# A change to a kernel

A Trainium2 kernel in raw Bass. Each change is traced through the code before it is run; then its result is given, and at the end why.

## The reference

~~~python
import numpy as np
import jax
import jax.numpy as jnp
def _softmax(x, axis=-1):
    return jax.nn.softmax(x, axis=axis)
def _gelu(x):
    return jax.nn.gelu(x, approximate=True)
def _silu(x):
    return jax.nn.silu(x)
def _sigmoid(x):
    return jax.nn.sigmoid(x)
def _layernorm(x, axis=-1, eps=1e-05):
    m = jnp.mean(x, axis=axis, keepdims=True)
    v = jnp.var(x, axis=axis, keepdims=True)
    return (x - m) / jnp.sqrt(v + eps)
def _scatter_add(tgt, idx, src, axis=0):
    return tgt.at[idx].add(src)
def _segment_sum(src, seg, n):
    return jax.ops.segment_sum(src, seg, n)
kernel_name = 'mk_adj_preln_d1_adj_r2_899471'
def setup_inputs(seed: int=0):
    np.random.seed(seed)
    _w = jnp.asarray
    def _rec_inputs():
        import jax
        import jax.numpy as jnp
        _gk = jax.random.key(seed)
        x = -0.0001071 + 1.001 * jax.random.normal(jax.random.fold_in(_gk, 1), (8, 1500, 64), jnp.float32)
        _a = jax.random.bernoulli(jax.random.fold_in(_gk, 2), 0.00266667, (8, 1500, 1500))
        _a = jnp.logical_or(_a, jnp.swapaxes(_a, -1, -2))
        _a = jnp.logical_or(_a, jnp.eye(1500, dtype=bool))
        _af = _a.astype(jnp.float32)
        adj = _af
        return (x, adj)
    x, adj = _rec_inputs()
    def _L0_gnn_setup():
        import jax, jax.numpy as jnp
        import numpy as np
        B, N, F = (2, 1500, 64)
        H, OUT, ATT = (4, 16, 16)
        DENSITY = 0.01
        key = jax.random.key(seed)
        ks = jax.random.split(key, 6)
        h = jax.random.normal(ks[0], (B, N, F), dtype=jnp.float32)
        a = (jax.random.uniform(ks[1], (B, N, N)) < DENSITY).astype(jnp.float32)
        glorot = lambda k, shape: jax.random.uniform(k, shape, jnp.float32, -1.0, 1.0) * jnp.sqrt(6.0 / (shape[-2] + shape[-1]))
        kernel = glorot(ks[2], (H, F, OUT))
        attention_kernel = glorot(ks[3], (H, F, ATT))
        attention_kernel_2 = glorot(ks[4], (H, F, ATT))
        bias = jax.random.normal(ks[5], (1, 1, H, OUT), dtype=jnp.float32) * 0.01
        return {'h': h, 'a': a, 'kernel': kernel, 'attention_kernel': attention_kernel, 'attention_kernel_2': attention_kernel_2, 'bias': bias}
    _L0_gnn_all = _L0_gnn_setup()
    _L0_gnn_in = {k: v for k, v in _L0_gnn_all.items() if k in ('kernel', 'attention_kernel', 'attention_kernel_2', 'bias')}
    del _L0_gnn_all
    return {'x': x, 'adj': adj, 'L0_gnn_kernel': _L0_gnn_in['kernel'], 'L0_gnn_attention_kernel': _L0_gnn_in['attention_kernel'], 'L0_gnn_attention_kernel_2': _L0_gnn_in['attention_kernel_2'], 'L0_gnn_bias': _L0_gnn_in['bias']}
def reference(x, adj, L0_gnn_kernel, L0_gnn_attention_kernel, L0_gnn_attention_kernel_2, L0_gnn_bias):
    import jax
    import jax.numpy as jnp
    def _L0_gnn_ref(h, a, kernel, attention_kernel, attention_kernel_2, bias):
        import jax, jax.numpy as jnp
        import numpy as np
        B, N, F = (2, 1500, 64)
        H, OUT, ATT = (4, 16, 16)
        DENSITY = 0.01
        feats = jnp.einsum('bnf,hfo->bhno', h, kernel)
        f_self = jnp.einsum('bnf,hfd->hbnd', h, attention_kernel)
        f_other = jnp.einsum('bnf,hfd->hbdn', h, attention_kernel_2)
        a_h = a[None]
        scores = jnp.einsum('hbnd,hbdm->hbnm', f_self, f_other)
        masked = a_h * scores
        masked = jnp.where(masked >= 0, masked, 0.2 * masked)
        masked = masked / jnp.sqrt(jnp.float32(ATT))
        masked = masked + jnp.where(a_h == 0, jnp.float32(-1000000000.0), jnp.float32(0.0))
        attn = jax.nn.softmax(masked, axis=-1)
        attn = attn * jnp.where(a_h == 0, jnp.float32(0.0), jnp.float32(1.0))
        attn = jnp.transpose(attn, (1, 0, 2, 3))
        node_features = jnp.einsum('bhnm,bhmo->bhno', attn, feats)
        node_features = node_features + jnp.transpose(bias, (0, 2, 1, 3))
        node_features = jax.nn.relu(node_features)
        node_features = jnp.transpose(node_features, (0, 2, 1, 3))
        return node_features.reshape(-1, N, H * OUT)
    h = jnp.maximum(_layernorm(x, axis=-1), 0.0)
    x = x + _L0_gnn_ref(h, adj, L0_gnn_kernel, L0_gnn_attention_kernel, L0_gnn_attention_kernel_2, L0_gnn_bias)
    return x
_drawn_inputs = setup_inputs
def setup_inputs(seed=0):
    import zlib
    import numpy as np
    out = dict(_drawn_inputs(seed))
    spreads = {}
    factors = {'L0_gnn_bias': 7.714}
    for name, (base, spread) in spreads.items():
        noise = np.random.default_rng([zlib.crc32(name.encode()), seed]).standard_normal(out[name].shape)
        drawn = base * np.exp(spread * noise) if base else spread * noise
        out[name] = jnp.asarray(drawn.astype(out[name].dtype))
    for name, factor in factors.items():
        out[name] = (out[name] * factor).astype(out[name].dtype)
    return out
~~~

## The kernel

This version passes the check below. Parts that the changes do not touch are left out, as marked.

~~~python
import numpy as np
B, N, F = 8, 1500, 64
H, D = 4, 16
P = 125
TILES = N // P
CHUNKS = 3
JT = TILES // CHUNKS
CN = JT * P
RING = 4
GROUPS = TILES // RING
UNITS = CHUNKS * TILES
PARTS = 6
KS = PARTS * D
SELF_PART = (0, 0, 0, 1, 1, 2)
OTHER_PART = (0, 1, 2, 0, 1, 0)
OC = D + 1
SLOPE = 0.2
EPS = 1e-5
BIG = float(2 ** 20)
TINY = 1e-30
SAFE = 192.0
BANK = 512
HEAD_STEPS = ("select", "adj", "leaky", "mask", "max", "negate", "keep", "recip", "scale")
TILE_STEPS = 1 + H * len(HEAD_STEPS) + 3
EARLY = 3
PLACED = 16 * 2 * PARTS
MASKED = 1e9
ACT_MASKS = (("steady", 0, 1), ("head", 0, 3), ("steady", 0, 3))
def gat_program(nc, x, adj, w_feat, w_self, w_other, bias, out):
    import concourse.bass as bass
    from concourse import mybir
    from contextlib import ExitStack
    f32, bf16, i32 = mybir.dt.float32, mybir.dt.bfloat16, mybir.dt.int32
    ALU, ACT, AX = mybir.AluOpType, mybir.ActivationFunctionType, mybir.AxisListType
    ds = bass.ds
    part_d = nc.dram_tensor("part_scratch", (2, H, D, 3, N), bf16, kind="Internal").ap()
# ... lines 37 to 40 left out
    with ctx:
        def sb(name, shape, dt):
            return ctx.enter_context(nc.sbuf_tensor(name, shape, dt))
        def pb(name, shape, dt):
            return ctx.enter_context(nc.psum_tensor(name, shape, dt))
        def sem(name):
            return ctx.enter_context(nc.semaphore(name))
        w_proj = sb("w_proj", [F, 2 * H * D], f32)
        w_f = sb("w_f", [F, H * D], f32)
        bias_bc = sb("bias_bc", [P, H * D], f32)
        ident_f = sb("ident_f", [128, 128], f32)
        ident_b = sb("ident_b", [128, 128], bf16)
        zeros = sb("zeros", [P, BANK], bf16)
        group_of = sb("group_of", [128, 32], bf16)
        half_neg = sb("half_neg", [P, TILES], f32)
# ... lines 56 to 67 left out
        part = sb("part", [128, 3, N], bf16)
        rest = sb("rest", [128, CN], f32)
        self_k = sb("self_k", [KS, 2, H, N], bf16)
        other_k = sb("other_k", [KS, 2, H, N], bf16)
        feats = sb("feats", [P, 2, TILES, H * OC], f32)
        norms = sb("norms", [96, B], f32)
        a_nat = sb("a_nat", [P, 2, JT, N], bf16)
        maskT = sb("maskT", [P, 2, TILES, CN], bf16)
        work = sb("work", [P, RING, H, CN], f32)
        ring_f = sb("ring_f", [P, RING, H, OC], f32)
        acc_sb = sb("acc_sb", [128, CN], f32)
        den = sb("den", [P, JT, H], f32)
        rec = sb("rec", [P, JT, H], f32)
        res = sb("res", [P, JT, H, D], f32)
        bank_a = pb("bank_a", [P, BANK], f32)
        banks_b = pb("banks_b", [P, H - 1, BANK], f32)
        tr_ps = pb("tr_ps", [P, JT, 256], bf16)
        acc_ps = pb("acc_ps", [128, BANK], f32)
        prep_ps = pb("prep_ps", [128, BANK], f32)
        o_ps = pb("o_ps", [P, JT, 128], f32)
# ... lines 88 to 100 left out
        g_other = self_k[0:F, :, :, :].rearrange("k s h n -> k (s h n)").bitcast(f32)[:, 0:N]
        g_head = self_k[0:F, :, :, :].rearrange("k s h n -> k (s h n)").bitcast(f32)[:, N:N + P]
        g_feats = feats[:, 0, :, :].rearrange("p m (h o) -> p m h o", h=H)
        g_banks = banks_b[:, :, 0:CN]
        self_f = self_k[:, :, :, :].rearrange("k s h n -> k (s h n)")
        other_f = other_k[:, :, :, :].rearrange("k s h n -> k (s h n)")
        a_nat_f = a_nat[:, :, :, :].rearrange("p s j n -> p (s j n)")
        maskT_f = maskT[:, :, :, :].rearrange("p s m n -> p (s m n)")
        feats_f = feats[:, :, :, :].rearrange("p s m c -> p (s m c)")
        const_loaded = sem("const_loaded")
        x_loaded = sem("x_loaded")
        const_made = sem("const_made")
        zero_made = sem("zero_made")
        adj_loaded = sem("adj_loaded")
# ... lines 115 to 119 left out
        split_g = sem("split_g")
        parts_out = sem("parts_out")
        parts_placed = sem("parts_placed")
        a_ready = sem("a_ready")
        b_ready = sem("b_ready")
        a_out = sem("a_out")
        b_out = sem("b_out")
        leaky = sem("leaky")
        probs = sem("probs")
        ring_ready = sem("ring_ready")
        unit_done = sem("unit_done")
        tr_made = sem("tr_made")
        tr_read = sem("tr_read")
        acc_read = sem("acc_read")
        o_made = sem("o_made")
        o_v = sem("o_v")
# ... lines 136 to 154 left out
        def U(b, c, m):
            return UNITS * b + TILES * c + m
        def K(b, c):
            return CHUNKS * b + c
        def HT(b, k):
            return 9 * b + 2 * k
        def PROJ(b, k):
            return 9 * b + 2 * k + 1
        def FEAT(b, k):
            return 9 * b + 6 + k
        def NORM(b):
            return 9 * b + 8
        def wait(eng, s, value):
            if isinstance(value, int) and value <= 0:
                return
            eng.wait_ge(s, value)
            if not isinstance(value, int) and (eng is nc.gpsimd or eng is nc.sync):
                eng.sem_inc(passed, 1)
        def read_mask(eng, t, k, m):
            to = maskT_f[:, ds((k % 2) * (TILES * CN) + CN * m, CN)].rearrange("p (j n) -> p j n", j=JT)
            wait(eng, tr_made, t + 1)
            if eng is nc.vector:
                ins = nc.vector.tensor_scalar(to, tr_ps[:, :, 0:P], -1.0, BIG, ALU.add, ALU.mult)
            else:
                ins = nc.scalar.activation(to, tr_ps[:, :, 0:P], ACT.Copy, bias=-BIG, scale=BIG)
            ins.then_inc(tr_read, 1)
        def by_flag(eng):
            eng.wait_ge(flag_made, 1)
            return eng.If(eng.value_load(flag[0:1, 0:1], min_val=0, max_val=1) == 1)
        def all_stored(eng):
            eng.wait_ge(stored, 16 * (B * CHUNKS + 1))
        def T(b, i):
            return TILES * b + i
        def VS(t, h, step):
            return TILE_STEPS * t + 1 + len(HEAD_STEPS) * h + HEAD_STEPS.index(step) + 1
        def norm_centre(eng, b):
            xb = x_sb[:, :, :, :].rearrange("p b i f -> p (b i f)")[:, ds(b * (TILES * F), TILES * F)]\
                .rearrange("p (i f) -> p i f", i=TILES)
            wait(eng, ln_v, 4 * b + 2)
            wait(eng, prep_made, HT(b - 1, 2) + 1)
            eng.tensor_tensor(centred[:, :, :], xb, mean[:, :].unsqueeze(2).to_broadcast([P, TILES, F]),
                              ALU.subtract).then_inc(ln_g, 1)
            wait(eng, ln_g, 4 * b + 1)
            eng.tensor_tensor(squared[:, :, :], centred[:, :, :], centred[:, :, :], ALU.mult).then_inc(ln_g, 1)
        def norm_rstd(b):
            wait(nc.gpsimd, ln_v, 4 * b + 4)
            nc.gpsimd.tensor_tensor(rstd[:, :], var_e[:, :], half_neg[:, :], ALU.pow).then_inc(ln_g, 1)
# ... lines 202 to 205 left out
        def split(eng, b, k):
            cols = slice(CN * k, CN * k + CN)
            if k == 0 and not isinstance(b, int):
                wait(eng, parts_out, 16 * (b - 1 + CHUNKS))
            wait(eng, prep_read, PROJ(b, k) + 1)
            n = 12 * b + 4 * k
            eng.tensor_copy(part[:, 0, cols], proj[:, cols]).then_inc(split_g, 1)
            wait(eng, split_g, n + 1)
            eng.tensor_tensor(rest[:, :], proj[:, cols], part[:, 0, cols], ALU.subtract).then_inc(split_g, 1)
            wait(eng, split_g, n + 2)
            eng.tensor_copy(part[:, 1, cols], rest[:, :]).then_inc(split_g, 1)
            wait(eng, split_g, n + 3)
            eng.tensor_tensor(part[:, 2, cols], rest[:, :], part[:, 1, cols], ALU.subtract).then_inc(split_g, 1)
            eng.tensor_tensor(proj_sq[:, cols], proj[:, cols], proj[:, cols], ALU.mult).then_inc(squared_g, 1)
        def finish(eng, b, c):
            n = 3 * K(b, c)
            xc = x_sb[:, :, :, :].rearrange("p b i f -> p (b i f)")[:, ds(K(b, c) * (JT * F), JT * F)]
            r = res[:, :, :, :].rearrange("p j h d -> p j (h d)")
            rf = res[:, :, :, :].rearrange("p j h d -> p (j h d)")
            wait(eng, o_v, n + 3)
            eng.tensor_tensor(r, r, bias_bc[:, :].unsqueeze(1).to_broadcast([P, JT, H * D]), ALU.add)\
              .then_inc(o_g, 1)
            wait(eng, o_g, n + 1)
            eng.tensor_scalar(rf, rf, 0.0, None, ALU.max).then_inc(o_g, 1)
            wait(eng, o_g, n + 2)
            eng.tensor_tensor(rf, rf, xc, ALU.add).then_inc(o_g, 1)
        @block.sync
        def _(sp):
            sp.dma_start(x_sb[:, 0, :, :], x_v[0]).then_inc(x_loaded, 16)
            sp.dma_start(w_proj[:, 0:H * D].rearrange("f (h d) -> f h d", h=H),
                         w_self.rearrange("h f d -> f h d")).then_inc(const_loaded, 16)
# ... lines 237 to 239 left out
                         w_feat.rearrange("h f d -> f h d")).then_inc(const_loaded, 16)
            sp.dma_start(bias_bc[:, :], bias.rearrange("a b h d -> (a b) (h d)").to_broadcast([P, H * D]))\
              .then_inc(const_loaded, 16)
            sp.wait_ge(x_loaded, 16)
            sp.dma_start(x_sb[:, 1, :, :], x_v[1]).then_inc(x_loaded, 16)
            def part_out(b, k=None):
                cols = slice(0, N) if k is None else slice(CN * k, CN * k + CN)
                wait(sp, split_g, 12 * (b + 1) if k is None else 4 * (k + 1))
                sp.dma_start(part_d.rearrange("s h d w n -> (s h d) w n")[:, :, cols], part[:, :, cols])\
                  .then_inc(parts_out, 16)
            def place(b, k=None):
                cols = slice(0, N) if k is None else slice(CN * k, CN * k + CN)
                wait(sp, parts_out, 16 * (b + CHUNKS if k is None else k + 1))
                if k is None:
                    wait(sp, b_ready, U(b - 1, 0, 0) + 1)
# ... lines 255 to 284 left out
            with by_flag(sp):
# ... lines 286 to 291 left out
                with sp.Fori(0, B * TILES - 1) as t:
# ... lines 293 to 296 left out
                    load(t + 1)
                sp.wait_ge(g_v, TILE_STEPS * B * TILES)
                sp.dma_start(outs[B * TILES - 1], res[:, 0, :, :].rearrange("p h d -> p (h d)")).then_inc(g_stored, 16)
                sp.wait_ge(g_stored, 16 * B * TILES)
        @block.gpsimd
        def _(pool):
            def load_adj(k):
                wait(pool, adj_loaded, 32 * k)
                wait(pool, tr_made, TILES * (k - 1))
                for rows in (slice(0, 112), slice(112, P)):
                    pool.dma_start(
                        a_nat_f[rows, ds((k % 2) * (JT * N), JT * N)].rearrange("p (o j n) -> p o j n", o=1, j=JT),
                        adj_v[ds(k, 1)].rearrange("o p j n -> p o j n")[rows]).then_inc(adj_loaded, 16)
            load_adj(0)
            nc.gpsimd.memset(ident_f[:, :], 0.0).then_inc(const_made, 1)
            nc.gpsimd.memset(ident_b[:, :], 0.0).then_inc(const_made, 1)
            nc.gpsimd.memset(group_of[:, 2 * H:], 0.0).then_inc(const_made, 1)
            nc.gpsimd.memset(group_of[:, 0:2 * H], 1.0).then_inc(const_made, 1)
            nc.gpsimd.memset(half_neg[:, :], -0.5).then_inc(const_made, 1)
            pool.wait_ge(const_made, 5)
            nc.gpsimd.affine_select(out=ident_f[:, :], in_=ident_f[:, :], compare_op=ALU.not_equal, fill=1.0,
                                    base=0, pattern=[[-1, 128]], channel_multiplier=1).then_inc(const_made, 1)
            nc.gpsimd.affine_select(out=ident_b[:, :], in_=ident_b[:, :], compare_op=ALU.not_equal, fill=1.0,
                                    base=0, pattern=[[-1, 128]], channel_multiplier=1).then_inc(const_made, 1)
            nc.gpsimd.affine_select(out=group_of[:, 0:2 * H], in_=group_of[:, 0:2 * H], compare_op=ALU.is_ge,
                                    fill=0.0, base=0, pattern=[[-D, 2 * H]], channel_multiplier=1)\
              .then_inc(const_made, 1)
            pool.wait_ge(const_made, 8)
            nc.gpsimd.affine_select(out=group_of[:, 0:2 * H], in_=group_of[:, 0:2 * H], compare_op=ALU.is_ge,
                                    fill=0.0, base=D - 1, pattern=[[D, 2 * H]], channel_multiplier=-1)\
              .then_inc(const_made, 1)
            def feed(b, c, m, s):
                u = U(b, c, m)
                wait(pool, unit_done, u - RING + 1)
                nc.gpsimd.tensor_copy(ring_f[:, s, :, :].rearrange("p h o -> p (h o)"),
                                      feats_f[:, ds((b % 2) * (TILES * H * OC) + (H * OC) * m, H * OC)])\
                  .then_inc(ring_ready, 1)
            def feeds(b, c, g, places=range(RING)):
                for s in places:
                    feed(b, c, g * RING + s, s)
            def head(b, c, first=False, last=False):
                if c == 0:
                    wait(pool, prep_read, FEAT(b, 1) + 1)
                feeds(b, c, 0, range(RING - 1))
                if c and not last:
                    split(pool, b + 1, 2 * (c - 1))
                feeds(b, c, 0, (RING - 1,))
                if not (last and c >= 1):
                    load_adj(K(b, c) + 2)
                if c == 0 and not first:
                    finish(pool, b - 1, CHUNKS - 1)
            def batch(b, last=False):
                if not last:
                    norm_centre(pool, b + 1)
                feeds(b, 0, 1)
                if not last:
                    norm_rstd(b + 1)
                    norm_scale(pool, b + 1)
                feeds(b, 0, 2)
                for c in range(1, CHUNKS):
                    head(b, c, last=last)
                    feeds(b, c, 1, range(2))
                    if c == 1 and not last:
                        split(pool, b + 1, 1)
                    feeds(b, c, 1, range(2, RING))
                    feeds(b, c, 2)
                    finish(pool, b, c - 1)
            pool.wait_ge(const_made, 9)
            pool.wait_ge(const_loaded, 64)
            pool.wait_ge(x_loaded, 16)
            norm_rstd(0)
            load_adj(1)
            head(0, 0, first=True)
            with pool.Fori(0, B - 1) as b:
                batch(b)
# ... lines 372 to 379 left out
        def _(act):
# ... lines 381 to 388 left out
            def read_feats(b, k, first=False):
                half = TILES // 2
                wait(act, prep_made, FEAT(b, k) + 1)
                if not first:
                    wait(act, ring_ready, U(b - 1, 0, 0) + 1)
                if first:
                    act.wait_ge(zero_made, 3)
                dst = feats_f[:, ds((b % 2) * (TILES * H * OC) + k * half * H * OC, half * H * OC)]\
                    .rearrange("p (t o) -> p t o", o=OC)[:, :, 0:D]
                nc.scalar.activation(dst, prep_ps[0:P, 0:half * F].rearrange("p (t o) -> p t o", o=D), ACT.Copy)\
                  .then_inc(prep_read, 1)
            def read_prep(b, step, first=False):
                if step < 6 and step % 2 == 0:
                    read_hT(b, step // 2)
                elif step < 6:
                    read_proj(b, step // 2)
                else:
                    read_feats(b, step - 6, first)
            def read_b(b, c, m, s):
                u = U(b, c, m)
                wait(act, b_ready, u + 1)
                wait(act, unit_done, u - RING + 1)
                nc.scalar.activation(work[:, s, 1:H, :], banks_b[:, :, 0:CN], ACT.Copy).then_inc(b_out, 1)
            def exps(u, s):
                wait(act, leaky, u + 1)
                nc.scalar.activation(work[:, s, :, :], work[:, s, :, :], ACT.Exp, scale=0.25).then_inc(probs, 1)
            def read_acc(k):
                wait(act, unit_done, TILES * (k + 1))
                nc.scalar.activation(acc_sb[:, :], acc_ps[:, 0:CN], ACT.Copy).then_inc(acc_read, 1)
            def head(b, c, first=False, last=False):
                for s in range(RING):
                    if s == RING - 1 and not first:
                        read_acc(K(b, c) - 1)
                    read_b(b, c, s, s)
                    if ("head", c, s) in ACT_MASKS and not (last and c == CHUNKS - 1):
                        read_mask(act, U(b, c, s) + TILES, K(b, c) + 1, s)
                    if c and not last:
                        read_prep(b + 1, RING * (c - 1) + s)
                    if not (first and s < 2):
                        exps(U(b, c, s) - 2, (s - 2) % RING)
            def steady(b, c, last_chunk=False):
                with act.Fori(1, GROUPS) as g:
                    for s in range(RING):
                        m = g * RING + s
                        read_b(b, c, m, s)
                        if ("steady", c, s) in ACT_MASKS and not last_chunk:
                            read_mask(act, U(b, c, m) + TILES, K(b, c) + 1, m)
                        exps(U(b, c, m) - 2, (s - 2) % RING)
            def batch(b, last=False):
                steady(b, 0)
                for c in range(1, CHUNKS):
                    head(b, c, last=last)
                    steady(b, c, last_chunk=last and c == CHUNKS - 1)
            for m in range(EARLY):
                read_mask(act, m, 0, m)
            for step in range(8):
                read_prep(0, step, first=True)
                read_mask(act, EARLY + step, 0, EARLY + step)
            for m in range(EARLY + 8, TILES):
                read_mask(act, m, 0, m)
            head(0, 0, first=True)
            with act.Fori(0, B - 1) as b:
                batch(b)
# ... lines 452 to 484 left out
        def _(dve):
# ... lines 486 to 488 left out
            def norm_sum(b):
                wait(dve, x_loaded, 16 * (b + 1))
                wait(dve, ln_g, 4 * b)
                xb = x_sb[:, :, :, :].rearrange("p b i f -> p (b i f)")[:, ds(b * (TILES * F), TILES * F)]\
                    .rearrange("p (i f) -> p i f", i=TILES)
                nc.vector.tensor_reduce(sums[:, :], xb, AX.X, ALU.add).then_inc(ln_v, 1)
                wait(dve, ln_v, 4 * b + 1)
                nc.vector.tensor_scalar(mean[:, :], sums[:, :], 1.0 / F, None, ALU.mult).then_inc(ln_v, 1)
            def norm_var(b):
                wait(dve, ln_g, 4 * b + 2)
                nc.vector.tensor_reduce(var_s[:, :], squared[:, :, :], AX.X, ALU.add).then_inc(ln_v, 1)
                wait(dve, ln_v, 4 * b + 3)
                nc.vector.tensor_scalar(var_e[:, :], var_s[:, :], 1.0 / F, EPS, ALU.mult, ALU.add).then_inc(ln_v, 1)
            def unit(b, c, m, s, part, last_chunk=False):
                u, k = U(b, c, m), K(b, c)
                wait(dve, a_ready, u + 1)
                wait(dve, unit_done, u - RING + 1)
                wait(dve, tr_read, u + 1)
                mask = maskT_f[:, ds((k % 2) * (TILES * CN) + CN * m, CN)]
                nc.vector.tensor_tensor(work[:, s, 0, :], bank_a[:, 0:CN], mask, ALU.add).then_inc(a_out, 1)
                if (part, c, s) not in ACT_MASKS and not last_chunk:
                    read_mask(dve, u + TILES, k + 1, m)
            def leak(u, s):
                wait(dve, a_out, u + 1)
                wait(dve, b_out, u + 1)
                w = work[:, s, :, :].rearrange("p h n -> p (h n)")
                nc.vector.scalar_tensor_tensor(w, w, SLOPE, w, ALU.mult, ALU.max).then_inc(leaky, 1)
            def chunk_end(b, c):
                n = 3 * K(b, c)
                o = o_ps[:, :, :].rearrange("p j (h r) -> p j h r", h=H)
                wait(dve, o_made, K(b, c) + 1)
                wait(dve, stored, 16 * (K(b, c) + 1))
                nc.vector.tensor_scalar(den[:, :, :], o[:, :, :, D], TINY, None, ALU.max).then_inc(o_v, 1)
                wait(dve, o_v, n + 1)
                nc.vector.reciprocal(rec[:, :, :], den[:, :, :]).then_inc(o_v, 1)
                wait(dve, o_v, n + 2)
                nc.vector.tensor_tensor(res[:, :, :, :], o[:, :, :, 0:D],
                                        rec[:, :, :].unsqueeze(3).to_broadcast([P, JT, H, D]), ALU.mult)\
                  .then_inc(o_v, 1)
            def read_norm(b):
                wait(dve, prep_made, NORM(b) + 1)
                nc.vector.tensor_reduce(norms[:, ds(b, 1)], prep_ps[0:96, 0:CN], AX.X, ALU.max).then_inc(prep_read, 1)
            def head(b, c, first=False, last=False):
                for s in range(RING):
                    unit(b, c, s, s, "head", last_chunk=last and c == CHUNKS - 1)
                    if not (first and s == 0):
                        leak(U(b, c, s) - 1, (s - 1) % RING)
                    if c == 0 and s == 0:
                        read_norm(b)
                if not first:
                    chunk_end(*((b - 1, CHUNKS - 1) if c == 0 else (b, c - 1)))
            def group(b, c, g, last_chunk=False):
                for s in range(RING):
                    unit(b, c, g * RING + s, s, "steady", last_chunk)
                    leak(U(b, c, g * RING + s) - 1, (s - 1) % RING)
            def steady(b, c, last_chunk=False):
                with dve.Fori(1, GROUPS) as g:
                    group(b, c, g, last_chunk)
            def batch(b, last=False):
                if not last:
                    norm_sum(b + 1)
                group(b, 0, 1)
                if not last:
                    norm_var(b + 1)
                group(b, 0, 2)
                for c in range(1, CHUNKS):
                    head(b, c, last=last)
                    steady(b, c, last_chunk=last and c == CHUNKS - 1)
            norm_sum(0)
            norm_centre(dve, 0)
            norm_var(0)
# ... lines 560 to 643 left out
        def _(pe):
# ... lines 645 to 653 left out
            def make_proj(b, k):
                wait(pe, prep_read, PROJ(b, k))
                mm(prep_ps[:, 0:CN], w_proj[:, :], hT[:, CN * k:CN * k + CN], start=True, stop=True)\
                    .then_inc(prep_made, 1)
            def make_feats(b, k):
                wait(pe, prep_read, FEAT(b, k))
                half = TILES // 2
                for t in range(half):
                    i = half * k + t
                    ins = mm(prep_ps[0:P, F * t:F * t + F], hT[:, P * i:P * i + P], w_f[:, :], start=True, stop=True)
                ins.then_inc(prep_made, 1)
            def make_norm(b):
                wait(pe, squared_g, CHUNKS * (b + 1))
                wait(pe, prep_read, NORM(b))
                for k in range(3):
                    ins = mm(prep_ps[32 * k:32 * k + 32, 0:CN], group_of[:, :], proj_sq[:, CN * k:CN * k + CN],
                             start=True, stop=True)
                ins.then_inc(prep_made, 1)
            def prep(b, step):
                if step < 6 and step % 2 == 0:
                    make_hT(b, step // 2)
                elif step < 6:
                    make_proj(b, step // 2)
                else:
                    make_feats(b, step - 6)
            def transpose_mask(t, k, m):
                wait(pe, tr_read, t)
                for j in range(JT):
                    ins = nc.tensor.transpose(tr_ps[:, j, 0:P],
                                              a_nat_f[:, ds((k % 2) * (JT * N) + j * N + P * m, P)],
                                              ident_b[0:P, 0:P])
                ins.then_inc(tr_made, 1)
            def scores(b, c, m):
                u, k = U(b, c, m), K(b, c)
                slot = (b % 2) * (H * N)
                mask = maskT_f[:, ds((k % 2) * (TILES * CN) + CN * m, CN)]
                def head_scores(h, to, stop):
                    return mm(to, other_f[:, ds(slot + h * N + P * m, P)], self_f[:, ds(slot + h * N + CN * c, CN)],
                              start=True, stop=stop)
                wait(pe, b_out, u)
                for h in range(1, H):
                    head_scores(h, banks_b[:, h - 1, 0:CN], False)
                wait(pe, tr_read, u + 1)
                for h in range(1, H):
                    ins = mm(banks_b[:, h - 1, 0:CN], ident_b[0:P, 0:P], mask, start=False, stop=True)
                ins.then_inc(b_ready, 1)
                wait(pe, a_out, u)
                head_scores(0, bank_a[:, 0:CN], True).then_inc(a_ready, 1)
            def multiply(u, s, start=False):
                wait(pe, ring_ready, u + 1)
                wait(pe, probs, u + 1)
                if start:
                    mm(acc_ps[:, 0:CN], zeros[:, 0:128], zeros[:, 0:CN], start=True, stop=True)
                for h in range(H):
                    ins = mm(acc_ps[32 * h:32 * h + OC, 0:CN], ring_f[:, s, h, :], work[:, s, h, :],
                             start=False, stop=True, skip_group_check=True)
                ins.then_inc(unit_done, 1)
            def turn_acc(k):
                wait(pe, acc_read, k + 1)
                for j in range(JT):
                    ins = nc.tensor.transpose(o_ps[:, j, :], acc_sb[:, P * j:P * j + P], ident_f[:, :])
                ins.then_inc(o_made, 1)
            def head(b, c, first=False, last=False):
                k = K(b, c)
                if c == 0:
                    wait(pe, parts_placed, PLACED if first else PLACED * (b + CHUNKS))
                for s in range(RING):
                    u = U(b, c, s)
                    if c == 1 and not last:
                        if s == 0:
                            wait(pe, ln_g, 4 * (b + 1) + 4)
                            pe.sem_inc(passed, 1)
                    scores(b, c, s)
                    if not (last and c == CHUNKS - 1):
                        if s == 0:
                            wait(pe, adj_loaded, 32 * (k + 2))
                        transpose_mask(u + TILES, k + 1, s)
                    if c == 0 and s == 0:
                        make_norm(b)
                    if c and not last:
                        prep(b + 1, RING * (c - 1) + s)
                    if s < 3:
                        if not first:
                            multiply(u - 3, (s - 3) % RING)
                    else:
                        if not first:
                            turn_acc(k - 1)
                        multiply(u - 3, 0, start=True)
            def steady(b, c, last_chunk=False):
                with pe.Fori(1, GROUPS) as g:
                    if c == 0:
                        wait(pe, parts_placed, PLACED * (b + g + 1))
                    for s in range(RING):
                        m = g * RING + s
                        u = U(b, c, m)
                        scores(b, c, m)
                        if not last_chunk:
                            transpose_mask(u + TILES, K(b, c) + 1, m)
                        multiply(u - 3, (s - 3) % RING)
            def batch(b, last=False):
                steady(b, 0)
                for c in range(1, CHUNKS):
                    head(b, c, last=last)
                    steady(b, c, last_chunk=last and c == CHUNKS - 1)
            pe.wait_ge(const_made, 9)
            pe.wait_ge(adj_loaded, 32)
            for m in range(EARLY):
                transpose_mask(m, 0, m)
            pe.wait_ge(const_loaded, 64)
            pe.wait_ge(zero_made, 3)
            pe.wait_ge(ln_g, 4)
            for step in range(8):
                prep(0, step)
                transpose_mask(EARLY + step, 0, EARLY + step)
            for m in range(EARLY + 8, TILES):
                transpose_mask(m, 0, m)
            head(0, 0, first=True)
            with pe.Fori(0, B - 1) as b:
                batch(b)
                head(b + 1, 0)
            batch(B - 1, last=True)
            pe.wait_ge(top_v, 1)
            mm(prep_ps[0:1, 0:96], top[:, :], ident_f[0:96, 0:96], start=True, stop=True).then_inc(top_turned, 1)
            for s in range(1, RING):
                multiply(U(B, 0, 0) - RING + s, s)
# ... lines 779 to 825 left out
_INS = ["x", "adj", "L0_gnn_kernel", "L0_gnn_attention_kernel", "L0_gnn_attention_kernel_2", "L0_gnn_bias"]
def kernel(**inputs):
# ... lines 828 to 832 left out
    for name in _INS:
        a = np.ascontiguousarray(inputs[name])
        arrays[name] = a
        args.append(nc.dram_tensor(name, a.shape, mybir.dt.from_np(a.dtype), kind="ExternalInput").ap())
    args.append(nc.dram_tensor("out", (B, N, H * D), mybir.dt.float32, kind="ExternalOutput").ap())
# ... lines 838 to 841 left out
~~~

## The check

Each version is built for the chip and then run in the instruction-level simulator with its race detector on. The run must end, and the outputs must be finite and agree with the reference within bounds. A version can fail by a data race, a semaphore race, a deadlock, NaN or inf, wrong values, a read of memory that it has not written, or a refusal by the build. The simulator fills memory that was never written with NaN and refuses most reads of bytes that still belong to an earlier tile. The race detector takes semaphore waits and drains, with what follows from them, as order. Queue order serves between TensorE's matmuls and transposes, except in the row-tile case below; on another engine it does not order a compute instruction's write after an earlier compute instruction's read, whatever the distance. It also counts as data races, when nothing orders them, two engines on one PSUM bank and 32-partition quadrant, reads included; two matmuls from different row tiles of one tiling mode into one bank and quadrant; and two Pool instructions in which different Q7 cores both read or both write the same 16 partitions, the cores being counted from each operand's start partition. A wait on an engine's compute instruction covers its earlier compute instructions. Most reads of SBUF or PSUM bytes last written under another tensor's name are refused, padding included.

## Change 1, to the kernel above

~~~diff
--- before.py
+++ after.py
@@ -22,10 +22,9 @@
 BANK = 512
 HEAD_STEPS = ("select", "adj", "leaky", "mask", "max", "negate", "keep", "recip", "scale")
 TILE_STEPS = 1 + H * len(HEAD_STEPS) + 3
-EARLY = 3
 PLACED = 16 * 2 * PARTS
 MASKED = 1e9
-ACT_MASKS = (("steady", 0, 1), ("head", 0, 3), ("steady", 0, 3))
+TWO_HEADS = ((0, 1), (1, 1), (2, 1))
 def gat_program(nc, x, adj, w_feat, w_self, w_other, bias, out):
     import concourse.bass as bass
     from concourse import mybir
@@ -49,7 +48,8 @@
         w_f = sb("w_f", [F, H * D], f32)
         bias_bc = sb("bias_bc", [P, H * D], f32)
         ident_f = sb("ident_f", [128, 128], f32)
-        ident_b = sb("ident_b", [128, 128], bf16)
+        edge_or_big = sb("edge_or_big", [P + 1, P], bf16)
+        ones = sb("ones", [1, CN], bf16)
         zeros = sb("zeros", [P, BANK], bf16)
         group_of = sb("group_of", [128, 32], bf16)
         half_neg = sb("half_neg", [P, TILES], f32)
@@ -71,17 +71,14 @@
         other_k = sb("other_k", [KS, 2, H, N], bf16)
         feats = sb("feats", [P, 2, TILES, H * OC], f32)
         norms = sb("norms", [96, B], f32)
-        a_nat = sb("a_nat", [P, 2, JT, N], bf16)
-        maskT = sb("maskT", [P, 2, TILES, CN], bf16)
+        a_nat = sb("a_nat", [P + 1, 2, JT, N], bf16)
         work = sb("work", [P, RING, H, CN], f32)
         ring_f = sb("ring_f", [P, RING, H, OC], f32)
         acc_sb = sb("acc_sb", [128, CN], f32)
         den = sb("den", [P, JT, H], f32)
         rec = sb("rec", [P, JT, H], f32)
         res = sb("res", [P, JT, H, D], f32)
-        bank_a = pb("bank_a", [P, BANK], f32)
-        banks_b = pb("banks_b", [P, H - 1, BANK], f32)
-        tr_ps = pb("tr_ps", [P, JT, 256], bf16)
+        score_ps = pb("score_ps", [P, 1 + H, BANK], f32)
         acc_ps = pb("acc_ps", [128, BANK], f32)
         prep_ps = pb("prep_ps", [128, BANK], f32)
         o_ps = pb("o_ps", [P, JT, 128], f32)
@@ -101,11 +98,10 @@
         g_other = self_k[0:F, :, :, :].rearrange("k s h n -> k (s h n)").bitcast(f32)[:, 0:N]
         g_head = self_k[0:F, :, :, :].rearrange("k s h n -> k (s h n)").bitcast(f32)[:, N:N + P]
         g_feats = feats[:, 0, :, :].rearrange("p m (h o) -> p m h o", h=H)
-        g_banks = banks_b[:, :, 0:CN]
+        g_banks = score_ps[:, 2:5, 0:CN]
         self_f = self_k[:, :, :, :].rearrange("k s h n -> k (s h n)")
         other_f = other_k[:, :, :, :].rearrange("k s h n -> k (s h n)")
         a_nat_f = a_nat[:, :, :, :].rearrange("p s j n -> p (s j n)")
-        maskT_f = maskT[:, :, :, :].rearrange("p s m n -> p (s m n)")
         feats_f = feats[:, :, :, :].rearrange("p s m c -> p (s m c)")
         const_loaded = sem("const_loaded")
         x_loaded = sem("x_loaded")
@@ -120,6 +116,8 @@
         split_g = sem("split_g")
         parts_out = sem("parts_out")
         parts_placed = sem("parts_placed")
+        ones_made = sem("ones_made")
+        ones_placed = sem("ones_placed")
         a_ready = sem("a_ready")
         b_ready = sem("b_ready")
         a_out = sem("a_out")
@@ -128,8 +126,6 @@
         probs = sem("probs")
         ring_ready = sem("ring_ready")
         unit_done = sem("unit_done")
-        tr_made = sem("tr_made")
-        tr_read = sem("tr_read")
         acc_read = sem("acc_read")
         o_made = sem("o_made")
         o_v = sem("o_v")
@@ -170,14 +166,8 @@
             eng.wait_ge(s, value)
             if not isinstance(value, int) and (eng is nc.gpsimd or eng is nc.sync):
                 eng.sem_inc(passed, 1)
-        def read_mask(eng, t, k, m):
-            to = maskT_f[:, ds((k % 2) * (TILES * CN) + CN * m, CN)].rearrange("p (j n) -> p j n", j=JT)
-            wait(eng, tr_made, t + 1)
-            if eng is nc.vector:
-                ins = nc.vector.tensor_scalar(to, tr_ps[:, :, 0:P], -1.0, BIG, ALU.add, ALU.mult)
-            else:
-                ins = nc.scalar.activation(to, tr_ps[:, :, 0:P], ACT.Copy, bias=-BIG, scale=BIG)
-            ins.then_inc(tr_read, 1)
+        def heads_of_dve(c, s):
+            return 2 if (c, s) in TWO_HEADS else 1
         def by_flag(eng):
             eng.wait_ge(flag_made, 1)
             return eng.If(eng.value_load(flag[0:1, 0:1], min_val=0, max_val=1) == 1)
@@ -240,6 +230,9 @@
                          w_feat.rearrange("h f d -> f h d")).then_inc(const_loaded, 16)
             sp.dma_start(bias_bc[:, :], bias.rearrange("a b h d -> (a b) (h d)").to_broadcast([P, H * D]))\
               .then_inc(const_loaded, 16)
+            sp.wait_ge(ones_made, 1)
+            sp.dma_start(a_nat_f[P:P + 1, :].rearrange("p (r n) -> p r n", n=CN),
+                         ones[:, :].unsqueeze(1).to_broadcast([1, 2 * JT * N // CN, CN])).then_inc(ones_placed, 16)
             sp.wait_ge(x_loaded, 16)
             sp.dma_start(x_sb[:, 1, :, :], x_v[1]).then_inc(x_loaded, 16)
             def part_out(b, k=None):
@@ -302,22 +295,23 @@
         def _(pool):
             def load_adj(k):
                 wait(pool, adj_loaded, 32 * k)
-                wait(pool, tr_made, TILES * (k - 1))
+                wait(pool, b_ready, TILES * (k - 1))
                 for rows in (slice(0, 112), slice(112, P)):
                     pool.dma_start(
                         a_nat_f[rows, ds((k % 2) * (JT * N), JT * N)].rearrange("p (o j n) -> p o j n", o=1, j=JT),
                         adj_v[ds(k, 1)].rearrange("o p j n -> p o j n")[rows]).then_inc(adj_loaded, 16)
             load_adj(0)
+            nc.gpsimd.memset(ones[:, :], 1.0).then_inc(ones_made, 1)
             nc.gpsimd.memset(ident_f[:, :], 0.0).then_inc(const_made, 1)
-            nc.gpsimd.memset(ident_b[:, :], 0.0).then_inc(const_made, 1)
+            nc.gpsimd.memset(edge_or_big[:, :], 0.0).then_inc(const_made, 1)
             nc.gpsimd.memset(group_of[:, 2 * H:], 0.0).then_inc(const_made, 1)
             nc.gpsimd.memset(group_of[:, 0:2 * H], 1.0).then_inc(const_made, 1)
             nc.gpsimd.memset(half_neg[:, :], -0.5).then_inc(const_made, 1)
             pool.wait_ge(const_made, 5)
             nc.gpsimd.affine_select(out=ident_f[:, :], in_=ident_f[:, :], compare_op=ALU.not_equal, fill=1.0,
                                     base=0, pattern=[[-1, 128]], channel_multiplier=1).then_inc(const_made, 1)
-            nc.gpsimd.affine_select(out=ident_b[:, :], in_=ident_b[:, :], compare_op=ALU.not_equal, fill=1.0,
-                                    base=0, pattern=[[-1, 128]], channel_multiplier=1).then_inc(const_made, 1)
+            nc.gpsimd.affine_select(out=edge_or_big[:, :], in_=edge_or_big[:, :], compare_op=ALU.not_equal, fill=BIG,
+                                    base=0, pattern=[[-1, P]], channel_multiplier=1).then_inc(const_made, 1)
             nc.gpsimd.affine_select(out=group_of[:, 0:2 * H], in_=group_of[:, 0:2 * H], compare_op=ALU.is_ge,
                                     fill=0.0, base=0, pattern=[[-D, 2 * H]], channel_multiplier=1)\
               .then_inc(const_made, 1)
@@ -325,6 +319,8 @@
             nc.gpsimd.affine_select(out=group_of[:, 0:2 * H], in_=group_of[:, 0:2 * H], compare_op=ALU.is_ge,
                                     fill=0.0, base=D - 1, pattern=[[D, 2 * H]], channel_multiplier=-1)\
               .then_inc(const_made, 1)
+            nc.gpsimd.affine_select(out=edge_or_big[:, :], in_=edge_or_big[:, :], compare_op=ALU.is_ge, fill=-BIG,
+                                    base=P - 1, pattern=[[0, P]], channel_multiplier=-1).then_inc(const_made, 1)
             def feed(b, c, m, s):
                 u = U(b, c, m)
                 wait(pool, unit_done, u - RING + 1)
@@ -341,8 +337,8 @@
                 if c and not last:
                     split(pool, b + 1, 2 * (c - 1))
                 feeds(b, c, 0, (RING - 1,))
-                if not (last and c >= 1):
-                    load_adj(K(b, c) + 2)
+                if not (last and c == CHUNKS - 1):
+                    load_adj(K(b, c) + 1)
                 if c == 0 and not first:
                     finish(pool, b - 1, CHUNKS - 1)
             def batch(b, last=False):
@@ -361,11 +357,10 @@
                     feeds(b, c, 1, range(2, RING))
                     feeds(b, c, 2)
                     finish(pool, b, c - 1)
-            pool.wait_ge(const_made, 9)
+            pool.wait_ge(const_made, 10)
             pool.wait_ge(const_loaded, 64)
             pool.wait_ge(x_loaded, 16)
             norm_rstd(0)
-            load_adj(1)
             head(0, 0, first=True)
             with pool.Fori(0, B - 1) as b:
                 batch(b)
@@ -406,9 +401,10 @@
                     read_feats(b, step - 6, first)
             def read_b(b, c, m, s):
                 u = U(b, c, m)
+                n = heads_of_dve(c, s)
                 wait(act, b_ready, u + 1)
                 wait(act, unit_done, u - RING + 1)
-                nc.scalar.activation(work[:, s, 1:H, :], banks_b[:, :, 0:CN], ACT.Copy).then_inc(b_out, 1)
+                nc.scalar.activation(work[:, s, n:H, :], score_ps[:, 1 + n:, 0:CN], ACT.Copy).then_inc(b_out, 1)
             def exps(u, s):
                 wait(act, leaky, u + 1)
                 nc.scalar.activation(work[:, s, :, :], work[:, s, :, :], ACT.Exp, scale=0.25).then_inc(probs, 1)
@@ -420,32 +416,23 @@
                     if s == RING - 1 and not first:
                         read_acc(K(b, c) - 1)
                     read_b(b, c, s, s)
-                    if ("head", c, s) in ACT_MASKS and not (last and c == CHUNKS - 1):
-                        read_mask(act, U(b, c, s) + TILES, K(b, c) + 1, s)
                     if c and not last:
                         read_prep(b + 1, RING * (c - 1) + s)
                     if not (first and s < 2):
                         exps(U(b, c, s) - 2, (s - 2) % RING)
-            def steady(b, c, last_chunk=False):
+            def steady(b, c):
                 with act.Fori(1, GROUPS) as g:
                     for s in range(RING):
                         m = g * RING + s
                         read_b(b, c, m, s)
-                        if ("steady", c, s) in ACT_MASKS and not last_chunk:
-                            read_mask(act, U(b, c, m) + TILES, K(b, c) + 1, m)
                         exps(U(b, c, m) - 2, (s - 2) % RING)
             def batch(b, last=False):
                 steady(b, 0)
                 for c in range(1, CHUNKS):
                     head(b, c, last=last)
-                    steady(b, c, last_chunk=last and c == CHUNKS - 1)
-            for m in range(EARLY):
-                read_mask(act, m, 0, m)
+                    steady(b, c)
             for step in range(8):
                 read_prep(0, step, first=True)
-                read_mask(act, EARLY + step, 0, EARLY + step)
-            for m in range(EARLY + 8, TILES):
-                read_mask(act, m, 0, m)
             head(0, 0, first=True)
             with act.Fori(0, B - 1) as b:
                 batch(b)
@@ -499,15 +486,11 @@
                 nc.vector.tensor_reduce(var_s[:, :], squared[:, :, :], AX.X, ALU.add).then_inc(ln_v, 1)
                 wait(dve, ln_v, 4 * b + 3)
                 nc.vector.tensor_scalar(var_e[:, :], var_s[:, :], 1.0 / F, EPS, ALU.mult, ALU.add).then_inc(ln_v, 1)
-            def unit(b, c, m, s, part, last_chunk=False):
-                u, k = U(b, c, m), K(b, c)
+            def unit(b, c, m, s):
+                u, n = U(b, c, m), heads_of_dve(c, s)
                 wait(dve, a_ready, u + 1)
                 wait(dve, unit_done, u - RING + 1)
-                wait(dve, tr_read, u + 1)
-                mask = maskT_f[:, ds((k % 2) * (TILES * CN) + CN * m, CN)]
-                nc.vector.tensor_tensor(work[:, s, 0, :], bank_a[:, 0:CN], mask, ALU.add).then_inc(a_out, 1)
-                if (part, c, s) not in ACT_MASKS and not last_chunk:
-                    read_mask(dve, u + TILES, k + 1, m)
+                nc.vector.tensor_copy(work[:, s, 0:n, :], score_ps[:, s % 2:s % 2 + n, 0:CN]).then_inc(a_out, 1)
             def leak(u, s):
                 wait(dve, a_out, u + 1)
                 wait(dve, b_out, u + 1)
@@ -530,20 +513,20 @@
                 nc.vector.tensor_reduce(norms[:, ds(b, 1)], prep_ps[0:96, 0:CN], AX.X, ALU.max).then_inc(prep_read, 1)
             def head(b, c, first=False, last=False):
                 for s in range(RING):
-                    unit(b, c, s, s, "head", last_chunk=last and c == CHUNKS - 1)
+                    unit(b, c, s, s)
                     if not (first and s == 0):
                         leak(U(b, c, s) - 1, (s - 1) % RING)
                     if c == 0 and s == 0:
                         read_norm(b)
                 if not first:
                     chunk_end(*((b - 1, CHUNKS - 1) if c == 0 else (b, c - 1)))
-            def group(b, c, g, last_chunk=False):
+            def group(b, c, g):
                 for s in range(RING):
-                    unit(b, c, g * RING + s, s, "steady", last_chunk)
+                    unit(b, c, g * RING + s, s)
                     leak(U(b, c, g * RING + s) - 1, (s - 1) % RING)
-            def steady(b, c, last_chunk=False):
+            def steady(b, c):
                 with dve.Fori(1, GROUPS) as g:
-                    group(b, c, g, last_chunk)
+                    group(b, c, g)
             def batch(b, last=False):
                 if not last:
                     norm_sum(b + 1)
@@ -553,7 +536,7 @@
                 group(b, 0, 2)
                 for c in range(1, CHUNKS):
                     head(b, c, last=last)
-                    steady(b, c, last_chunk=last and c == CHUNKS - 1)
+                    steady(b, c)
             norm_sum(0)
             norm_centre(dve, 0)
             norm_var(0)
@@ -676,29 +659,27 @@
                     make_proj(b, step // 2)
                 else:
                     make_feats(b, step - 6)
-            def transpose_mask(t, k, m):
-                wait(pe, tr_read, t)
-                for j in range(JT):
-                    ins = nc.tensor.transpose(tr_ps[:, j, 0:P],
-                                              a_nat_f[:, ds((k % 2) * (JT * N) + j * N + P * m, P)],
-                                              ident_b[0:P, 0:P])
-                ins.then_inc(tr_made, 1)
-            def scores(b, c, m):
-                u, k = U(b, c, m), K(b, c)
+            def scores(b, c, m, s):
+                u, k, n = U(b, c, m), K(b, c), heads_of_dve(c, s)
                 slot = (b % 2) * (H * N)
-                mask = maskT_f[:, ds((k % 2) * (TILES * CN) + CN * m, CN)]
-                def head_scores(h, to, stop):
-                    return mm(to, other_f[:, ds(slot + h * N + P * m, P)], self_f[:, ds(slot + h * N + CN * c, CN)],
-                              start=True, stop=stop)
+                before_two = heads_of_dve(c, s - 1) == 2 if s else any((x, RING - 1) in TWO_HEADS for x in range(CHUNKS))
+                def masked_scores(h):
+                    bank = s % 2 if h == 0 else 1 + h
+                    for j in range(JT):
+                        mm(score_ps[:, bank, P * j:P * j + P], a_nat_f[:, ds((k % 2) * (JT * N) + j * N + P * m, P)],
+                           edge_or_big[:, :], start=j == 0, stop=j == 0, skip_group_check=True)
+                    return mm(score_ps[:, bank, 0:CN], other_f[:, ds(slot + h * N + P * m, P)],
+                              self_f[:, ds(slot + h * N + CN * c, CN)], start=False, stop=True, skip_group_check=True)
                 wait(pe, b_out, u)
-                for h in range(1, H):
-                    head_scores(h, banks_b[:, h - 1, 0:CN], False)
-                wait(pe, tr_read, u + 1)
-                for h in range(1, H):
-                    ins = mm(banks_b[:, h - 1, 0:CN], ident_b[0:P, 0:P], mask, start=False, stop=True)
+                for h in range(H - 1, n - 1, -1):
+                    if h == 1 and before_two:
+                        wait(pe, a_out, u)
+                    ins = masked_scores(h)
                 ins.then_inc(b_ready, 1)
-                wait(pe, a_out, u)
-                head_scores(0, bank_a[:, 0:CN], True).then_inc(a_ready, 1)
+                wait(pe, a_out, u - 1)
+                for h in range(n):
+                    ins = masked_scores(h)
+                ins.then_inc(a_ready, 1)
             def multiply(u, s, start=False):
                 wait(pe, ring_ready, u + 1)
                 wait(pe, probs, u + 1)
@@ -715,6 +696,7 @@
                 ins.then_inc(o_made, 1)
             def head(b, c, first=False, last=False):
                 k = K(b, c)
+                wait(pe, adj_loaded, 32 * (k + 1))
                 if c == 0:
                     wait(pe, parts_placed, PLACED if first else PLACED * (b + CHUNKS))
                 for s in range(RING):
@@ -723,11 +705,7 @@
                         if s == 0:
                             wait(pe, ln_g, 4 * (b + 1) + 4)
                             pe.sem_inc(passed, 1)
-                    scores(b, c, s)
-                    if not (last and c == CHUNKS - 1):
-                        if s == 0:
-                            wait(pe, adj_loaded, 32 * (k + 2))
-                        transpose_mask(u + TILES, k + 1, s)
+                    scores(b, c, s, s)
                     if c == 0 and s == 0:
                         make_norm(b)
                     if c and not last:
@@ -739,34 +717,27 @@
                         if not first:
                             turn_acc(k - 1)
                         multiply(u - 3, 0, start=True)
-            def steady(b, c, last_chunk=False):
+            def steady(b, c):
                 with pe.Fori(1, GROUPS) as g:
                     if c == 0:
                         wait(pe, parts_placed, PLACED * (b + g + 1))
                     for s in range(RING):
                         m = g * RING + s
                         u = U(b, c, m)
-                        scores(b, c, m)
-                        if not last_chunk:
-                            transpose_mask(u + TILES, K(b, c) + 1, m)
+                        scores(b, c, m, s)
                         multiply(u - 3, (s - 3) % RING)
             def batch(b, last=False):
                 steady(b, 0)
                 for c in range(1, CHUNKS):
                     head(b, c, last=last)
-                    steady(b, c, last_chunk=last and c == CHUNKS - 1)
-            pe.wait_ge(const_made, 9)
-            pe.wait_ge(adj_loaded, 32)
-            for m in range(EARLY):
-                transpose_mask(m, 0, m)
+                    steady(b, c)
+            pe.wait_ge(const_made, 10)
             pe.wait_ge(const_loaded, 64)
             pe.wait_ge(zero_made, 3)
             pe.wait_ge(ln_g, 4)
             for step in range(8):
                 prep(0, step)
-                transpose_mask(EARLY + step, 0, EARLY + step)
-            for m in range(EARLY + 8, TILES):
-                transpose_mask(m, 0, m)
+            pe.wait_ge(ones_placed, 16)
             head(0, 0, first=True)
             with pe.Fori(0, B - 1) as b:
                 batch(b)
~~~

### Trace

1. The diff, in order.
- Constants: `EARLY` and `ACT_MASKS` go, `TWO_HEADS` holds (0,1), (1,1), (2,1).
- SBUF: `ident_b` and `maskT` go; `edge_or_big` [126,125], `ones` [1,500] and a 126th row of `a_nat` arrive.
- PSUM: `score_ps` [P,5,BANK] replaces `bank_a`, `banks_b`, `tr_ps`; `g_banks` is its banks 2:5.
- Semaphores: `ones_made`, `ones_placed` in; `tr_made`, `tr_read` out.
- SP: a broadcast DMA into row 125 of `a_nat`.
- Pool: `load_adj` waits on `b_ready`, is called with K+1, and a tenth `const_made` increment is added.
- ACT and DVE: `read_mask` removed, head split by `heads_of_dve`, DVE add becomes a copy.
- PE: transposes removed, mask added by matmul, `a_out` waits changed, `adj_loaded` wait moved to the top of `head`.

2. Space. `score_ps` takes 5 banks, `acc_ps`, `prep_ps` and `o_ps` (4*128*4 = 2048 bytes) one each: 8. SBUF shrinks by about 24000 bytes of `maskT`. Both fit.

3. Does `edge_or_big` hold the right values? The first select tests p - n != 0, so rows 0..124 get BIG on the diagonal and row 125 stays 0 because n stops at 124. The second tests 124 - p >= 0, false only at p = 125, which gets -BIG. The matmul gives out[q,n] = BIG*a[n,q] - BIG*1: 0 on an edge, -2^20 elsewhere, exact in bf16 and fp32. Column P*j+n matches the old `(j n)` layout. Adding the score afterwards leaves edge scores exact. Non-edges reach exp near -52429 and give 0, as the old additive mask did.

4. Ordering of those selects. Increments 1 to 5 are memsets, 6 to 8 selects, the first edge select being the seventh. `pool.wait_ge(const_made, 8)` stands before the ninth and tenth, so the in-place second edge select sees finished bytes. PE waits for 10. All operands start at partition 0, so the Q7 cores keep to their own partitions.

5. Row 125. `ones` is memset on Pool with `ones_made`; SP waits for 1. Destination: 12000 elements as [1,24,500]; source [1,1,500] broadcast to [1,24,500]. Shapes agree and each destination byte is named once. `load_adj` writes rows 0:112 and 112:125 only. PE executes `pe.wait_ge(ones_placed, 16)` before `head(0, 0, first=True)`, the first reader. Pool issues `load_adj(0)` and then the memset with no wait between them that could fail, so SP cannot stick.

6. Accumulation bits. In each bank j=0 has start=True, which by the Trainium skill's PSUM page clears the bits of the bank in the written quadrants. Columns 125..499 then have clear bits, so j=1..3 overwrite. The score matmul with start=False finds every bit set and adds. Each group keeps its bank to itself until complete. Operands: K=126 on both sides for the mask, K=96 for scores, M=125, N at most 500: legal.

7. Bank use. Head 0 is in bank s%2, heads 1, 2, 3 in banks 2, 3, 4. With n=1 DVE reads `s % 2:s % 2 + 1` and ACT 2:5 into heads 1:4. With s=1, n=2, DVE reads 1:3 (heads 0, 1) and ACT 3:5 into heads 2:4. No bank is shared by the two readers, and all four heads are filled.

8. Can PE overwrite a bank still being read?
- s=1 (u=1): `wait(pe, b_out, 1)`, banks 4 and 3 written; then a_out >= 0 is skipped, banks 1 and 2 written. Bank 2 was read by ACT in unit 0, covered by b_out 1. Bank 1 is unused yet.
- s=2 (u=2): b_out 2, banks 4, 3; `before_two` is true, so a_out 2 precedes bank 2, which DVE read in unit 1. Bank 0 was read in unit 0.
- s=3 (u=3): bank 2 was read by ACT in unit 2, b_out 3. Bank 1 was read by DVE in unit 1, a_out >= 2 holds.
- u=4, s=0: bank 0 last read by unit 2, wait a_out 3. `before_two` is False and unit 3's head 1 went to ACT, b_out 4.
A chunk has 12 units, so parity carries over chunks and batches; u=287 (s=3) follows the s=3 line. Each hazard has its wait.

9. Could the new a_out wait inside the b part deadlock? For u=2, DVE needs a_ready 2, incremented in unit 1's a part, already issued. Mid-run DVE's unit(u-1) needs unit_done u-4, supplied by multiply(u-5) or earlier, and the leak before it needs only older b_out. No cycle.

10. `load_adj(k)` waits `b_ready` >= 12(k-1), yet head 0 of unit 12(k-1)-1 still reads slot k%2 after that increment. Does the DMA race with it? With k=K+1 the call follows `feeds(b, c, 0, (RING - 1,))`, whose wait is unit_done >= (12K+3)-3 = 12K. That is multiply of unit 12K-1, issued by PE after scores of 12K+2. PE completes matmuls in order, so head 0 of 12K-1 has finished reading. For K=1: load 2 into slot 0 waits unit_done 12, covering units 0..11. For K=22: load 23, slot 1, waits 264. The feed wait orders it; the `b_ready` wait alone would not.

11. Load coverage. Load 0 is up front, heads K=0..22 issue 1..23, and the last head (c=2) issues none: 24 loads. PE waits 32(k+1), which load k completes; load k+1 cannot start before that count, since it waits adj_loaded 32(k+1) too. Load k is issued once unit_done reaches 12(k-1), which PE reaches at s=2 of chunk k-1. No hang.

12. Did removed waits order anything else? `work[:, s]` rewrites by both engines keep `unit_done`. `place` waits b_ready of U(b-1,0,0)+1, a unit later than the slot's last reader, so it covers that reader's a part. `o_ps` reuse is a chunk away, behind later DVE leaks that PE sees through `probs`. `prep_ps` keeps its own `prep_made`/`prep_read` chain.

13. The generic path's `g_banks` keeps shape [P,3,500]. Its users are left out, as are `mm`, `make_hT`, `store`; nothing printed contradicts them. PE reaches it after the final multiplies, whose `probs` follow `leaky` and both bank reads.

14. Weighing: no fault found. The riskiest access is the adjacency reload against head 0's late read of `a_nat`, closed by the `unit_done` wait in `feed`; next is bank 2 at s=2, closed by `wait(pe, a_out, u)` under `before_two`. The forecast is a pass.

Verdict before the run: it passes the check (chance of passing: 88 in 100).

### Result

The version passed the check.

## Why change 1 passed

A near version gave wrong values:

~~~text
output 0 (8, 1500, 64): relative error 1.588e-01 (under 2e-2 is asked for); farthest at (2, 698, 49): 0.8852781057357788 for 2.752135992050171
~~~

From that version to this one:

~~~diff
--- before.py
+++ after.py
@@ -668,5 +668,5 @@
                     for j in range(JT):
                         mm(score_ps[:, bank, P * j:P * j + P], a_nat_f[:, ds((k % 2) * (JT * N) + j * N + P * m, P)],
-                           edge_or_big[:, :], start=True, stop=True)
+                           edge_or_big[:, :], start=j == 0, stop=j == 0, skip_group_check=True)
                     return mm(score_ps[:, bank, 0:CN], other_f[:, ds(slot + h * N + P * m, P)],
                               self_f[:, ds(slot + h * N + CN * c, CN)], start=False, stop=True, skip_group_check=True)
~~~

The place most easily broken is `masked_scores`: four mask matmuls fill column blocks 0–124, 125–249, 250–374 and 375–499 of one PSUM bank, then one score matmul with `start=False` must add over all 500 columns.

The deciding rule is the Trainium skill's PSUM page: a group's first matmul clears the written-bits of the whole 2 KiB bank in the quadrants written, not the data. A matmul without that flag adds where the bit is set and overwrites where it is clear.

With `start=j == 0` only the first block clears. The blocks for j = 1, 2, 3 find clear bits, overwrite and set them. All 500 columns are then set, and the score is added to the mask everywhere.

The near version had `start=True` on each block. Every one cleared the bits of the blocks before it, so only columns 375–499 stayed set. By that rule the score overwrote the mask in columns 0–374, leaving non-edges unmasked for three of four row blocks. The values stay finite, which fits the reported relative error of 1.588e-01. Only those flags and `skip_group_check=True` differ, so the run pins the fault to this line. The per-column account is derived, since the message names no bank.

On a chip. No chip run of this version is shown, and a pass in the simulator leaves that open.

The trace in hindsight. The forecast was right. Step 6 decided it: j = 0 clears, the other three blocks overwrite, the score adds. The near run confirms that this flag matters. Recounted: `ones` is repeated 24 times for 12000 elements; the last reload, load 23, stands behind `unit_done` 264; 24 loads serve 24 chunks; unit 287 is the last. The pass settles for the simulator the doubts of step 8 on bank 2, of step 9 on the added wait and of step 10 on the late read of `a_nat`. Step 13 rested on left-out lines, as it stated.

To carry over. When several matmuls fill column blocks of one PSUM bank before a matmul accumulates over all of them, check that only the first carries the start flag, since each start clears the written-bits of the whole bank in its quadrants.
